# A change to a kernel

A Trainium2 kernel in raw Bass. Each change is traced through the code before it is run; then its result is given, and at the end why.

## The inputs

From the reference program:

~~~python
kernel_name = 'mk_gnn_resnorm_d4_gnn_r16_5ee241'
~~~

The reference program's inputs, by name, type and shape:

~~~text
x: float32 [6250, 16]
src: int32 [200000]
dst: int32 [200000]
edge_attr_16: float32 [200000, 16]
edge_attr_8: float32 [200000, 8]
edge_type_8: int32 [200000]
node_vec1: float32 [6250, 1]
L0_gnn_W_msg: float32 [16, 256]
L0_gnn_b_msg: float32 [256]
L0_gnn_W_attn: float32 [16, 256]
L0_gnn_b_attn: float32 [256]
L1_gnn_W1: float32 [8, 16, 16]
L1_gnn_root1: float32 [16, 16]
L1_gnn_b1: float32 [16]
L1_gnn_W2: float32 [8, 16, 16]
L1_gnn_root2: float32 [16, 16]
L1_gnn_b2: float32 [16]
L2_gnn_W_msg_tp: float32 [16, 8, 16]
L2_gnn_W_msg_lin: float32 [16, 16]
L2_gnn_W_upd_tp: float32 [16, 16, 16]
L2_gnn_W_upd_lin: float32 [16, 16]
L3_gnn_edge_w: float32 [3, 8, 256]
L3_gnn_edge_b: float32 [3, 256]
L3_gnn_root_w: float32 [3, 16, 16]
L3_gnn_root_b: float32 [3, 16]
L3_gnn_bn_gamma: float32 [2, 16]
L3_gnn_bn_beta: float32 [2, 16]
L3_gnn_pred_w: float32 [16, 16]
L3_gnn_pred_b: float32 [16]
~~~

## The kernel

This version passes the check below. Parts that the changes do not touch are left out, as marked.

~~~python
from contextlib import ExitStack
import concourse.bass as bass
from concourse import mybir
F32 = mybir.dt.float32
I32 = mybir.dt.int32
I16 = mybir.dt.int16
BF16 = mybir.dt.bfloat16
F32R = mybir.dt.float32r
ALU = mybir.AluOpType
ACT = mybir.ActivationFunctionType
X = mybir.AxisListType.X
N, D = 6250, 16
EDGES, E = 200000, 200704
NP, NJ, JT = 6272, 56, 49
CH, T = 128, 1568
# ... lines 16 to 18 left out
TB0, NB0 = 8, 196
# ... lines 20 to 25 left out
NG, HG = 24, 8
# ... lines 27 to 45 left out
    def at(self, n):
        return self.sem, n + self.base
# ... lines 48 to 56 left out
    def on(self, d):
        return Blk(self.i, self.k + d, self.n, self.tb, self.u)
    def count(self, per, more):
        return self.i * (self.u * per) + (self.k * per + more)
# ... lines 61 to 64 left out
def due(count):
    return not isinstance(count, int) or count > 0
# ... lines 67 to 87 left out
def program(nc, io, out):
    ctx = ExitStack()
    with ctx:
# ... lines 91 to 99 left out
        def dram(name, shape, dt=F32):
            return nc.dram_tensor(name, shape, dt, kind="Internal").ap()
        V, S, PE, PO, SP = nc.vector, nc.scalar, nc.tensor, nc.gpsimd, nc.sync
        table8 = dram("node_table8", (NP, 8 * D))
        table9 = dram("node_table9", (NP, 9 * D))
        sums = dram("running_sums", (E + 8, D))
# ... lines 106 to 122 left out
        before = sb("chain_mask", [CH, CH])
# ... lines 124 to 146 left out
        PS = ctx.enter_context(nc.psum_tensor("PS", [128, 8, 512], F32))
# ... lines 148 to 176 left out
        dst_c = io["dst"].rearrange("(p t) -> p t", p=CH)
        ea8_c = io["edge_attr_8"].rearrange("(p t) f -> p t f", p=CH)
        src_c = io["src"].rearrange("(p t) -> p t", p=CH)
        dst_blocks = io["dst"].rearrange("(b t) -> b t", t=32)
# ... lines 181 to 189 left out
        def setup_sync():
# ... lines 191 to 196 left out
            SP.dma_start(xn[:, 0:48, :], io["x"][0:6144, :].rearrange("(j p) f -> p j f", p=128)).then_inc(*x_in.up(16))
            SP.dma_start(xn[0:N - 6144, 48, :], io["x"][6144:N, :]).then_inc(*x_in.up(16))
# ... lines 199 to 367 left out
        idx = [sb(f"idx{k}", [CH, TB0], I32, L) for k in range(U0)]
        flb = [sb(f"flb{k}", [CH, TB0, 3], F32, L) for k in range(U0)]
        h = [sb(f"h{k}", [CH, TB0, D], F32, L) for k in range(U0)]
        efT = [sb(f"efT{k}", [128, 2, CH], F32, L) for k in range(U0)]
        M = [sb(f"M{k}", [CH, TB0, C2], F32, L) for k in TWO]
        ST = [sb(f"ST{k}", [CH, 2, TB0, C2], F32, L) for k in range(U0)]
        minus = sb("minus_ident", [128, 128], F32, L)
        e2 = sb("e2", [CH, TB0, C2], F32, L)
        PX = [sb(f"PX{k}", [CH, 2, TB0, C2], F32, L) for k in range(U0)]
        wa = PS[0:CH, 0:2, :].rearrange("p b (t c) -> p (b t) c", c=C2)
        wm = PS[0:CH, 2:4, :].rearrange("p b (t c) -> p (b t) c", c=C2)
        below = PS[0:CH, 4:8, :].rearrange("p b (t c) -> p (b t) c", c=C2)
        cf = [sb(f"cf{k}", [CH, C2], F32, L) for k in TWO]
        SEARCH_PER, SEARCH_TAIL, SEARCH_VECTOR_TAIL = 2, 16, 8
        SEARCH_2 = U0 * (SEARCH_TAIL - SEARCH_VECTOR_TAIL) + 2
        found = ExitStack()
        g2 = sb("lasts_got", [128, JT, LASTS], I32, found)
        g3 = g2[:, :, :].rearrange("p j c -> p (j c)")[:, 0:JT * 32].rearrange("p (j c) -> p j c", c=32)
        def search_pool(js):
            if js[0] == 0:
                PO.wait_ge(*full_up.next())
                PO.nop(nofuse=True)
            for j in js:
                PO.indirect_dma_start(g2[:, j, :], None, io["dst_lasts"],
                                      bass.IndirectOffsetOnAxis(ap=at_i[0][:, j:j + 1], axis=0)).then_inc(*lasts_in.up(16))
        def search_pool_2(js):
            if js[0] == 0:
                PO.wait_ge(*block_up.next())
                PO.nop(nofuse=True)
            for j in js:
                PO.indirect_dma_start(g3[:, j, :], None, dst_blocks,
                                      bass.IndirectOffsetOnAxis(ap=at_i[1][:, j:j + 1], axis=0)).then_inc(*block_in.up(16))
        def search_vector():
            at_most = g2[:, :, :].bitcast(F32)
            V.wait_ge(*lasts_in.next(16 * JT))
            V.tensor_tensor(at_most, g2[:, :, :], bc(nid[:, :], LASTS, 2), ALU.is_le).then_inc(*vd.up())
            V.wait_ge(*vd.now())
            V.tensor_reduce(at_f[:, :], at_most, X, ALU.add).then_inc(*vd.up())
            V.wait_ge(*vd.now())
            V.scalar_tensor_tensor(out=at_f[:, :], in0=full[:, :], scalar=float(LASTS), in1=at_f[:, :],
                                   op0=ALU.mult, op1=ALU.add).then_inc(*vd.up())
            V.wait_ge(*vd.now())
            V.tensor_scalar(at_f[:, :], at_f[:, :], float(E // 32 - 1), None, ALU.min).then_inc(*vd.up())
            V.wait_ge(*vd.now())
            V.tensor_copy(at_i[1][:, :], at_f[:, :]).then_inc(*block_up.up())
        def count_in_blocks():
            at_most = g3.bitcast(F32)
            V.wait_ge(*block_in.next(16 * JT))
            V.tensor_tensor(at_most, g3, bc(nid[:, :], 32, 2), ALU.is_le).then_inc(*vd.up())
            V.wait_ge(*vd.now())
            V.tensor_reduce(has[:, :], at_most, X, ALU.add).then_inc(*vd.up())
            V.wait_ge(*vd.now())
            V.scalar_tensor_tensor(out=upto[:, 1:], in0=at_f[:, :], scalar=32.0, in1=has[:, :],
                                   op0=ALU.mult, op1=ALU.add).then_inc(*v2t.up())
        def search_vector_2():
            V.wait_ge(*t2v.next())
            V.tensor_tensor(has[:, :], upto[:, 1:], PS[:, 0, 0:JT], ALU.is_gt).then_inc(*vd.up())
            V.tensor_scalar(at_f[:, :], upto[:, 1:], -1.0 - E, None, ALU.add).then_inc(*vd.up())
            V.tensor_scalar(begin_f[:, :], PS[:, 0, 0:JT], -float(SKIP), None, ALU.add).then_inc(*vd.up())
            V.tensor_copy(first_idx[:, :], first_of[:, :]).then_inc(*vd.up())
            V.wait_ge(*vd.now())
            V.tensor_tensor(at_f[:, :], at_f[:, :], has[:, :], ALU.mult).then_inc(*vd.up())
            V.tensor_tensor(begin_f[:, :], begin_f[:, :], has[:, :], ALU.mult).then_inc(*vd.up())
            V.wait_ge(*vd.now())
            V.tensor_scalar(begin_idx[:, :], begin_f[:, :], float(SKIP), None, ALU.add).then_inc(*vd.up())
            V.tensor_scalar(end_idx[:, 0:JT], at_f[:, :], float(E), None, ALU.add).then_inc(*vd.up())
            V.wait_ge(*vd.now())
        def search_tensor():
            PE.wait_ge(*v2t.next())
            PE.matmul(PS[:, 0, 0:JT], down[0][:, :], upto[:, 1:], start=True, stop=False)
            PE.matmul(PS[:, 0, 0:JT], down[1][:, :], upto[:, 0:JT], start=False, stop=True).then_inc(*t2v.up())
        l_clear, w_in = signal("l0_cleared"), signal("l0_weights")
        l_ix = four("l_ix")
        l_in, l_fl, l_g, l_st, l_ms = four("l_in"), four("l_fl"), four("l_g"), four("l_st"), four("l_ms")
        l_wa, l_wm, l_e2, l_fw, l_bw, l_a = sem("l_wa"), sem("l_wm"), sem("l_e2"), sem("l_fw"), sem("l_bw"), sem("l_a")
# ... lines 443 to 450 stand in the diff
        m_rows_c = m_rows.rearrange("(p t) c -> p t c", p=CH)
        def l0_first_vector():
            V.tensor_scalar(minus[:, :], ident[:, :], -1.0, None, ALU.mult).then_inc(*l_clear.up())
            V.memset(waug[:, :], 0.0).then_inc(*l_clear.up())
            V.memset(M[1][:, TB0 - 1, :], 0.0).then_inc(*l_clear.up())
            V.memset(ST[U0 - 1][:, :, TB0 - 1, :], 0.0).then_inc(*l_clear.up())
            V.wait_ge(*l_clear.now())
        def l0_first_sync():
            SP.wait_ge(*l_clear.next(4))
            for q in range(4):
                for o, w, b in ((0, "L0_gnn_W_attn", "L0_gnn_b_attn"), (C2, "L0_gnn_W_msg", "L0_gnn_b_msg")):
                    SP.dma_start(waug[32 * q:32 * q + D, o:o + C2], io[w]).then_inc(*w_in.up(16))
                    SP.dma_start(waug[32 * q + D:32 * q + D + 1, o:o + C2], io[b].rearrange("(a n) -> a n", a=1))\
                        .then_inc(*w_in.up(16))
            SP.wait_ge(*w_in.now())
        def l0_sync():
            def load_sources(b):
                if due(n := b.slot(16 * TB0, 0)):
                    SP.wait_ge(l_g[b.k], n)
                    SP.nop(nofuse=True)
                SP.dma_start(idx[b.k][:, :], src_c[:, b.cols()]).then_inc(l_ix[b.k], 16)
            def load_in(b):
                if due(n := b.on(-U0).count(2, 2)):
                    SP.wait_ge(l_wm, n)
                    SP.nop(nofuse=True)
                SP.dma_start(efT[b.k][:, :, :], io["edge_attr_16_t"][:, bass.ds(b.i * (2 * U0) + 2 * b.k, 2), :])\
                    .then_inc(l_in[b.k], 16)
            def load_fl(b):
                if due(n := b.on(-U0).count(TB0, TB0)):
                    SP.wait_ge(l_s, n)
                    SP.nop(nofuse=True)
                SP.dma_start(flb[b.k][:, :, :], flags[:, b.cols(), :]).then_inc(l_fl[b.k], 16)
            def store_sums(b):
                SP.wait_ge(l_s, b.count(TB0, TB0))
                SP.nop(nofuse=True)
                for c in TWO:
                    SP.dma_start(s_rows_c[c][:, b.cols(), :], ST[b.k][:, c, :, :]).then_inc(l_st[b.k], 16)
            def store_maxima(b):
                SP.wait_ge(l_bw, b.count(TB0 - 1, TB0 - 1))
                SP.nop(nofuse=True)
                SP.dma_start(m_rows_c[:, b.cols(), :], M[b.k % 2][:, :, :]).then_inc(l_ms[b.k], 16)
            def first(b):
                for k in range(3):
                    load_sources(b.on(k))
                load_in(b)
                load_fl(b)
                load_in(b.on(1))
            def body(b):
                if b.on(3).exists():
                    load_sources(b.on(3))
                if b.on(2).exists():
                    load_in(b.on(2))
                if b.on(1).exists():
                    load_fl(b.on(1))
                if b.on(-1).exists():
                    store_maxima(b.on(-1))
                if b.on(-2).exists():
                    store_sums(b.on(-2))
            def last(b):
                store_maxima(b)
                store_sums(b.on(-1))
                store_sums(b)
            loop(SP, body, NB0, TB0, first=first, last=last, u=U0)
            for k in range(U0):
                SP.wait_ge(l_st[k], 32 * NB0 // U0)
                SP.wait_ge(l_ms[k], 16 * NB0 // U0)
        def l0_pool():
            def gather(b):
                PO.wait_ge(l_ix[b.k], b.slot(16, 16))
                if due(n := b.on(-U0).count(1, 1)):
                    PO.wait_ge(l_t, n)
                    PO.nop(nofuse=True)
# ... lines 523 to 529 stand in the diff
                    n = U0 * b.i + b.k - (NB0 - U0 * SEARCH_TAIL)
                    if n < SEARCH_2 and SEARCH_PER * n < JT:
                        search_pool(range(SEARCH_PER * n, min(SEARCH_PER * n + SEARCH_PER, JT)))
                    m = n - SEARCH_2
                    if m >= 0 and SEARCH_PER * m < JT:
                        search_pool_2(range(SEARCH_PER * m, min(SEARCH_PER * m + SEARCH_PER, JT)))
            loop(PO, gather, NB0, TB0, u=U0, tail=SEARCH_TAIL)
# ... lines 537 to 581 stand in the diff
                for n in (3, 2, 1, 0):
                    less_maxima(b, n)
                search_tensor()
                weigh(b.on(-1), 1, 1)
                weigh(b, 0, 1)
                weigh(b, 1, 1)
            loop(PE, body, NB0, TB0, first=first, last=last, u=U0)
        def l0_scalar():
            def exp_half(b, half):
                S.wait_ge(l_le, b.count(2, 2 - half))
                if due(n := b.on(-U0).count(TB0, TB0)):
                    S.wait_ge(l_s, n)
# ... lines 594 to 604 stand in the diff
                act.then_inc(l_x, 1)
            loop(S, body, NB0, TB0, u=U0)
# ... lines 607 to 615 stand in the diff
            def forward(b, q):
# ... lines 617 to 630 stand in the diff
                if due(k := b.count(TB0 - 1, n)):
                    V.wait_ge(l_bw, k)
                V.scalar_tensor_tensor(out=m[:, q, :], in0=m[:, q + 1, :], scalar=flb[b.k][:, q, 2:3],
                                       in1=m[:, q, :], op0=ALU.add, op1=ALU.max).then_inc(l_bw, 1)
            def factor(b):
                V.wait_ge(l_bw, b.count(TB0 - 1, TB0 - 1))
                if due(n := b.on(-2).count(1, 1)):
                    V.wait_ge(l_q, n)
                V.scalar_tensor_tensor(out=cf[b.k % 2][:, :], in0=M[1 - b.k % 2][:, TB0 - 1, :],
                                       scalar=flb[b.k][:, 0, 0:1], in1=M[b.k % 2][:, 0, :],
                                       op0=ALU.add, op1=ALU.subtract).then_inc(l_a, 1)
            def exp_by_source(b):
                P = PX[b.k]
                V.wait_ge(l_ex, b.count(3, 3))
                if due(n := b.on(-U0).count(TB0, TB0)):
                    V.wait_ge(l_s, n)
                V.tensor_tensor(P[:, 1, 0:OWN, :].rearrange("p t (i o) -> p t i o", i=D),
                                P[:, 0, 0:OWN, :].rearrange("p t (i o) -> p t i o", i=D),
                                bc(h[b.k][:, 0:OWN, :], D, 3), ALU.mult).then_inc(l_t, 1)
            def carried(b):
                if due(n := b.slot(32, 0)):
                    V.wait_ge(l_st[b.k], n)
                V.wait_ge(l_ex, b.count(3, 3))
                if due(n := b.count(TB0, 0)):
# ... lines 655 to 678 stand in the diff
                if a:
                    backward(a, 0)
                if c:
# ... lines 682 to 688 stand in the diff
                    exp_by_source(c)
                if a:
                    backward(a, 3)
                if c:
# ... lines 693 to 717 stand in the diff
                    count_in_blocks()
            def last(b):
                backward(b, 0)
                carried(b.on(-1))
                backward(b, 1)
                exp_by_source(b.on(-1))
                for n in range(2, TB0 - 1):
                    backward(b, n)
                factor(b)
                for c in (b.on(-1), b):
# ... lines 728 to 739 stand in the diff
        l0_first_sync()
        nc.all_engine_barrier()
        l0_sync()
        l0_pool()
        l0_tensor()
        l0_scalar()
        l0_vector()
        nc.all_engine_barrier()
        found.close()
        end = TB0 - 1
        last_m, last_s = M[1][:, end, :], ST[U0 - 1][:, :, end, :]
        mT = [sb(f"mT{k}", [128, 3, CH + 1], F32, L) for k in TWO]
        w1 = sb("w1", [128, CH], F32, L)
        w2 = sb("w2", [128, CH], F32, L)
        rsc = sb("rsc", [128, CH], F32, L)
        inT = sb("inT", [128, 3, CH], F32, L)
        px = PX[0][:, :, :, :].rearrange("p a t c -> p (a t c)")
        carry, got, mt = px[:, 0:3 * C2], px[:, 3 * C2:6 * C2], px[:, 6 * C2:7 * C2]
        ea = px[:, 7 * C2:9 * C2].rearrange("p (a c) -> p a c", a=2)
        q_got, q_new, q_put = signal("rows_got"), signal("rows_merged"), signal("rows_put")
        def two_of(ap):
            return ap.rearrange("p (a c) -> p a c", a=2)
        def chain_tensor():
            for k in TWO:
                for c in range(3):
                    of = last_s[:, c - 1, 128 * k:128 * k + 128] if c else last_m[:, 128 * k:128 * k + 128]
                    PE.transpose(PS[:, c, 0:CH], of, ident[0:CH, 0:CH]).then_inc(*t2v.up())
                PE.wait_ge(*v2t.next(3))
                for c in range(3):
                    PE.transpose(PS[0:CH, 4 + c, 0:128], mT[k][:, c, 0:CH], ident[:, :]).then_inc(*t2v.up())
        def chain_scalar():
            for k in TWO:
                S.wait_ge(*v2s.next(2))
                S.activation(w1[:, :], w1[:, :], ACT.Exp).then_inc(*s2v.up())
                S.activation(w2[:, :], w2[:, :], ACT.Exp).then_inc(*s2v.up())
            S.wait_ge(*v2s.next(2))
            S.activation(ea[:, :, :], ea[:, :, :], ACT.Exp).then_inc(*s2v.up())
        def chain_pool():
            PO.indirect_dma_start(got[:, 0:C2], None, m_rows,
                                  bass.IndirectOffsetOnAxis(ap=patch_sum_src[:, 0:1], axis=0)).then_inc(*q_got.up(16))
            for c in TWO:
                PO.indirect_dma_start(got[:, C2 + c * C2:2 * C2 + c * C2], None, s_rows[c],
                                      bass.IndirectOffsetOnAxis(ap=patch_sum_src[:, 0:1], axis=0)).then_inc(*q_got.up(16))
            PO.wait_ge(*q_new.next())
            PO.nop(nofuse=True)
            for c in TWO:
                PO.indirect_dma_start(s_rows[c], bass.IndirectOffsetOnAxis(ap=patch_sum[:, 0:1], axis=0),
                                      got[:, C2 + c * C2:2 * C2 + c * C2], None, bounds_check=lim_s, oob_is_err=False)\
                    .then_inc(*q_put.up(16))
            PO.wait_ge(*q_put.now())
        def chain_vector():
            V.tensor_scalar(rsc[:, :], cc_row[:, :], BIG, -BIG, ALU.mult, ALU.add).then_inc(*vd.up())
            for k in TWO:
                V.memset(mT[k][:, :, :], 0.0).then_inc(*vd.up())
            for k in TWO:
                V.wait_ge(*t2v.next(3))
                V.wait_ge(*vd.now())
                V.tensor_copy(inT[:, :, :], PS[:, 0:3, 0:CH]).then_inc(*v2t.up())
                V.wait_ge(*v2t.now())
                V.tensor_tensor_scan(mT[k][:, 0, 1:], rsc[:, :], inT[:, 0, :], 0.0, ALU.add, ALU.max).then_inc(*vd.up())
# ... lines 800 to 835 left out
        def rows_pool():
            for k in range(7):
                for j in range(7):
                    for c in TWO:
                        PO.indirect_dma_start(rb[k][:, j, c * C2:c * C2 + C2], None, s_rows[c],
                                              bass.IndirectOffsetOnAxis(ap=end_idx[:, 7 * k + j:7 * k + j + 1], axis=0))\
                            .then_inc(r_in[k], 16)
        def rows_vector():
            for k in range(7):
                js = slice(7 * k, 7 * k + 7)
# ... lines 846 to 905 left out
        def times_tensor(more=False):
            PE.wait_ge(*bd_up.next())
            PE.wait_ge(*xT_up.next())
            for k in range(7):
                mm = PE.matmul(PS[:, 2 + k // 4, 128 * (k % 4):128 * (k % 4) + 128],
                               xT[:, 128 * k:128 * k + 128], blockdiag[:, :, :].rearrange("p g o -> p (g o)"), start=(not more or k % 4 == 0), stop=not more)
            mm.then_inc(*prod_up.up())
        def carried_tensor():
            for g in range(NPG):
                PE.wait_ge(*node_up.next())
                for j in range(4 * g, min(4 * g + 4, JT)):
                    mm = PE.matmul(prod_ps[:, D * j:D * j + D], node_of[g % 3][:, 128 * (j % 4):128 * (j % 4) + 128], carried[:, :],
                                   start=False, stop=(j in (31, JT - 1)))
                mm.then_inc(*node_used.up())
# ... lines 920 to 955 left out
        more = sb("more", [CH, 2, 8], F32, L)
# ... lines 957 to 966 left out
        def coef_sync():
            SP.dma_start(tyi[:, :], io["edge_type_8"].rearrange("(p t) -> p t", p=CH)).then_inc(*ty_in.up(16))
# ... lines 969 to 993 left out
        def coef_vector():
# ... lines 995 to 1013 left out
            for k, (row, of) in enumerate(((fr, last_of), (fr, first_of), (lr, last_of), (lr, first_of))):
                V.tensor_scalar(q_[k][:, :], row[:, :], of[:, 0:1], None, ALU.is_equal).then_inc(*vd.up())
# ... lines 1016 to 1156 left out
        def expand_tensor(R, x, wide):
# ... lines 1158 to 1160 left out
            for k in range(7):
# ... lines 1162 to 1164 left out
                for q in range(4):
                    mm = PE.matmul(PS[:, at + q, 0:2 * R * D], xT[:, 128 * k:128 * k + 128],
                                   wide[:, 2 * q:2 * q + 2, :].rearrange("p s n -> p (s n)"))
                mm.then_inc(*tab_ps.up())
# ... lines 1169 to 1195 left out
        def conv(no, name, edge, weights, always=None):
            L, early, expanding = ExitStack(), ExitStack(), ExitStack()
            both = always is not None
            R = 9 if both else 8
# ... lines 1200 to 1205 left out
            yr, yg, run, turned, kp, hot_ = [], [], [], [], [], []
# ... lines 1207 to 1217 left out
            def buffers():
                for k in TWO:
# ... lines 1220 to 1223 left out
                    turned.append(sb(f"{name}turned{k}", [CH, TBC, D], F32, L))
# ... lines 1225 to 1228 left out
            LAG = 2 if both else 1
# ... lines 1230 to 1240 left out
            def rows(b, half, from_):
                return from_[some(b, NG + 16 * half, 16), :].rearrange("(a t) c -> a (t c)", a=1).to_broadcast([128, 2048])
            def load_low(b, half):
                if not make:
                    return
                if due(n := b.on(-1).count(4 * KT, 2 * KT * half + 2 * KT)):
                    SP.wait_ge(*h_oh.at(n))
                    SP.nop(nofuse=True)
                SP.dma_start(rb2[half][:, :], rows(b, half, pick_b)).then_inc(h_rb[half].sem, 16)
            def load_high(b, half):
                if due(n := groups(b.on(-1), 4 * half + 4)):
                    SP.wait_ge(*h_mk.at(n))
                    SP.nop(nofuse=True)
                for h in TWO:
                    of = pick_a[h, some(b, NG + 16 * half, 16), :].rearrange("(a t) c -> a (t c)", a=1)
                    SP.dma_start(ra[half][64 * h:64 * h + 64, :], of.to_broadcast([64, 2048])).then_inc(h_ra[half].sem, 16)
# ... lines 1257 to 1269 left out
            def conv_sync():
                def store_sums(b):
                    SP.wait_ge(*c_tp.at(b.count(1, 1)))
                    SP.nop(nofuse=True)
                    SP.dma_start(sums_c[:, b.cols(), :], turned[b.k][:, :, :]).then_inc(c_st[b.k].sem, 16)
                def first(b):
                    for half in TWO:
                        load_low(b.on(1), half)
                        load_high(b.on(1), half)
# ... lines 1279 to 1293 left out
            def conv_pool():
                def gather(b):
# ... lines 1296 to 1300 left out
                    for q in range(NG):
# ... lines 1302 to 1307 left out
                        PO.indirect_dma_start(to, None, table, bass.IndirectOffsetOnAxis(ap=ix[b.k][:, q:q + 1], axis=0))\
                            .then_inc(c_g[b.k].sem, 16)
                loop(PO, gather, **LOOP)
            def conv_tensor():
                def pick_rows(b, q, m0, m1):
# ... lines 1313 to 1316 left out
                    for m in range(m0, m1):
# ... lines 1318 to 1321 left out
                        mm = PE.matmul(PS[:, 4 + q % 2, :], parts[:, n % 2, n // 2, :],
                                       hot_[q % 2][:, n // 2, :], start=(m == 0), stop=(m == PICKS - 1))
                    if m0 < m1 == PICKS:
                        mm.then_inc(h_g.sem, 1)
                def weigh_rows(b, q):
# ... lines 1327 to 1329 left out
                    for r in range(4):
                        mm = PE.matmul(weighed(q)[:, r, 0:R * D], mx[q % (1 + LAG)][:, 128 * r:128 * r + 128],
                                       every[:, 0:R, :].rearrange("p r o -> p (r o)"))
                    mm.then_inc(h_sel.sem, 1)
# ... lines 1334 to 1364 left out
            def conv_scalar():
# ... lines 1366 to 1384 left out
                def turn(b):
# ... lines 1386 to 1388 left out
                    S.activation(turned[b.k][:, :, :], run[b.k][:, :, :].rearrange("p f t -> p t f"), ACT.Copy)\
# ... lines 1390 to 1416 left out
            def conv_vector():
# ... lines 1418 to 1444 left out
                def scale_picked(b, q):
# ... lines 1446 to 1450 left out
                    ts = slice(NG - Y0 + 4 * q, NG - Y0 + 4 * q + 4)
                    V.tensor_tensor(yg[b.k][:, ts, 0:8 * D].rearrange("p t (r o) -> p t r o", r=8),
                                    weighed(q)[:, :, 0:8 * D].rearrange("p t (r o) -> p t r o", r=8),
                                    bc(co[b.k][:, ts, :], D, 3), ALU.mult).then_inc(c_pr.sem, 1)
                def scale_gathered(b, n):
                    ts = slice(4 * n, 4 * n + 4)
# ... lines 1457 to 1459 left out
                    prods = yg[b.k][:, ts, 0:8 * D].rearrange("p t (r o) -> p t r o", r=8)
                    V.tensor_tensor(prods, prods, bc(co[b.k][:, ts, :], D, 3), ALU.mult).then_inc(c_sc.sem, 1)
                def halve(b, ts, width):
                    y = yg[b.k]
                    V.tensor_tensor(y[:, ts, 0:width], y[:, ts, 0:width], y[:, ts, width:2 * width], ALU.add)\
                        .then_inc(c_tr.sem, 1)
                def by_feature(b, ts):
                    return run[b.k][:, :, ts].rearrange("p f t -> p t f")
# ... lines 1468 to 1472 left out
                def add_both(b, k):
# ... lines 1474 to 1476 left out
                    elif k in (6, 7, 8, 9, 14, 15, 16):
# ... lines 1478 to 1482 left out
                        halve(b, slice(8 * n, 8 * n + 8), 4 * D)
                    elif k in (10, 11, 17, 18):
                        n = k - 10 if k < 12 else k - 15
                        V.wait_ge(*c_tr.at(b.count(NTR, (2, 4, 9, 10)[n])))
                        halve(b, slice(14 * n, 14 * n + 14), 2 * D)
                    elif k in (12, 19):
                        n = (k - 12) // 7
                        V.wait_ge(*c_tr.at(b.count(NTR, 6 + 6 * n)))
                        halve(b, slice(28 * n, 28 * n + 28), D)
                    elif k in (13, 20):
# ... lines 1493 to 1499 left out
                        ts = slice(28 * n, 28 * n + 28)
                        V.tensor_tensor(by_feature(b, ts), y[:, ts, 0:D], y[:, ts, 8 * D:], ALU.add).then_inc(c_msg.sem, 1)
# ... lines 1502 to 1505 left out
                def add_typed(b, k):
                    y = yg[b.k]
                    if k == 0:
                        V.wait_ge(*c_g[b.k].at(b.slot(16 * NG, 16 * NG)))
                        run_free(b)
                        V.tensor_tensor(by_feature(b, slice(0, NG)), yr[b.k][:, :, :], bc(norm[:, some(b, 0, NG)], D, 2),
                                        ALU.mult).then_inc(c_msg.sem, 1)
                    elif k < 5:
                        V.wait_ge(*c_pr.at(groups(b, 2 * k)))
                        halve(b, slice(8 * k - 8, 8 * k), 4 * D)
                    elif k < 7:
                        n = k - 5
                        V.wait_ge(*c_tr.at(b.count(NTR, 2 + 2 * n)))
                        halve(b, slice(16 * n, 16 * n + 16), 2 * D)
                    elif k == 7:
                        V.wait_ge(*c_tr.at(b.count(NTR, 6)))
                        V.tensor_tensor(by_feature(b, slice(NG, TBC)), y[:, :, 0:D], y[:, :, D:2 * D], ALU.add)\
# ... lines 1523 to 1587 left out
            def ends_pool():
                for j in range(JT):
                    PO.indirect_dma_start(agg[:, j, :], None, sums,
                                          bass.IndirectOffsetOnAxis(ap=end_idx[:, j:j + 1], axis=0)).then_inc(s_agg, 16)
            def prepare():
# ... lines 1593 to 1596 left out
                for half in TWO:
                    load_low(b, half)
                    load_high(b, half)
# ... lines 1600 to 1651 left out
        def begin_pool():
            PO.wait_ge(*x_done.now())
            PO.nop(nofuse=True)
            for j in range(JT):
                PO.indirect_dma_start(x_first, bass.IndirectOffsetOnAxis(ap=begin_idx[:, j:j + 1], axis=0), xn[:, j, :], None,
# ... lines 1657 to 1659 left out
            PO.indirect_dma_start(chunk_x[:, :], None, x_rows, bass.IndirectOffsetOnAxis(ap=first_idx[:, 0:1], axis=0))\
                .then_inc(*x_put.up(16))
            PO.wait_ge(*x_put.now())
        def conv_by_source(wide):
            L = ExitStack()
            G, HT, HX = TB // 4, TB // 2, TB // 4
            GX = HX * D
# ... lines 1667 to 1693 left out
            dst_cols = io["dst"].rearrange("(p t) -> p t", p=CH)
# ... lines 1695 to 1742 left out
            def m_pool():
                def gather(b):
# ... lines 1745 to 1748 left out
                    for q in range(HT):
                        PO.indirect_dma_start(yg[b.k][:, q, :], None, table8,
                                              bass.IndirectOffsetOnAxis(ap=ix[b.k][:, q:q + 1], axis=0)).then_inc(m_g[b.k], 16)
                loop(PO, gather, NB, TB)
            def m_tensor():
                def turn_x(b):
# ... lines 1755 to 1757 left out
                    for h in TWO:
                        mm = PE.transpose(x_ps[:, 128 * h:128 * h + 128],
                                          xs[:, HX * h:HX * h + HX, :].rearrange("p t f -> p (t f)"), ident[:, :])
                    mm.then_inc(c_turn, 1)
                def rows_of(b, h):
# ... lines 1763 to 1766 left out
                    for t0, t1 in ((0, 4), (4, HX)):
                        mm = PE.matmul(y_ps(h)[:, t0 * 128:t1 * 128], xt[0:GX, h, :],
                                       wide[0:GX, t0:t1, :].rearrange("p t n -> p (t n)"))
                    mm.then_inc(c_y, 1)
                def spread(b, q):
                    PE.wait_ge(c_lhs, b.count(G, q + 1))
                    for two in TWO:
                        j = 2 * q + two
                        PE.wait_ge(c_wd, b.count(2 * G, j + 1))
                        for r in TWO:
                            for part in TWO:
                                for k in TWO:
                                    mm = PE.matmul(PS[:, 6 + k, 0:A7 // 2], lhs[(G * b.k + q) % 2][:, 2 * two + r, part, :],
                                                   hr[(2 * G * b.k + j) % 4][:, r, k * A7 // 2:(k + 1) * A7 // 2],
                                                   start=False, stop=False)
                        mm.then_inc(c_ag, 1)
# ... lines 1783 to 1855 left out
            def m_vector():
# ... lines 1857 to 1860 left out
                def carry_on(b):
# ... lines 1862 to 1871 left out
                    row = xr[b.k][:, :, :].rearrange("p f t -> p (f t)")
                    V.tensor_tensor_scan(row, kx[b.k][:, :, :].rearrange("p f t -> p (f t)"), row, 0.0, ALU.mult, ALU.add)\
                        .then_inc(c_fill, 1)
                def weigh(b, h):
                    if h == 0:
                        V.wait_ge(m_co[b.k], b.slot(16, 16))
                    if h < 2:
                        V.wait_ge(c_y, b.count(2, h + 1))
                        ts = slice(HT + HX * h, HT + HX * h + HX)
                        rows = y_ps(h).rearrange("p (t r o) -> p t r o", t=HX, r=8)
                    else:
                        V.wait_ge(m_g[b.k], b.slot(16 * HT, 16 * HT))
                        ts = slice(0, HT)
                        rows = yg[b.k][:, ts, :].rearrange("p t (r o) -> p t r o", r=8)
                    V.tensor_tensor(yg[b.k][:, ts, :].rearrange("p t (r o) -> p t r o", r=8), rows,
                                    bc(co[b.k][:, ts, :], D, 3), ALU.mult).then_inc(c_pr, 1)
# ... lines 1888 to 1914 left out
                def by_group(b, q):
# ... lines 1916 to 1920 left out
                    ts = slice(4 * q, 4 * q + 4)
                    V.tensor_tensor(lhs[(G * b.k + q) % 2][:, :, :, :].rearrange("p t r (a f) -> p (t r) a f", a=8),
                                    bc(mhl[b.k][:, ts, :, :].rearrange("p t r f -> p (t r) f"), 8, 2),
                                    bc(mkb[b.k][:, ts, :].rearrange("p t (r a) -> p (t r) a", r=2), D, 3), ALU.mult).then_inc(c_lhs, 1)
                def first(b):
                    carry_on(b)
                def body(b):
                    pv = b.on(-1) if b.on(-1).exists() else None
                    for q in range(G):
# ... lines 1930 to 1934 left out
                        if q in (0, 1, 2):
                            weigh(b, q)
# ... lines 1937 to 2012 left out
        def log_softmax_scalar():
            S.wait_ge(*soft_up.next())
            S.activation(tn[:, :, :], hn[:, :, :], ACT.Exp).then_inc(*exp_up.up())
# ... lines 2016 to 2018 left out
        typed_convs = [conv(n, f"r{n}", coefs, io["L1_gnn_" + W].rearrange("r i o -> i r o")) for n, W in enumerate(("W1", "W2"))]
        for n, (root, bias) in enumerate((("root1", "b1"), ("root2", "b2"))):
# ... lines 2021 to 2035 left out
            times_sync(io["L1_gnn_" + root])
            row_sync(io["L1_gnn_" + bias])
# ... lines 2038 to 2052 left out
        wide2 = expand_nodes("e2", xn, io["L2_gnn_W_msg_tp"], hold)
# ... lines 2054 to 2059 left out
        def update_sync():
            SP.dma_start(wu[:, :, :], io["L2_gnn_W_upd_tp"].rearrange("(a i) h k -> (i h) a k", a=2)).then_inc(*wu_in.up(16))
            times_sync(io["L2_gnn_W_msg_lin"])
            times_sync(io["L2_gnn_W_upd_lin"])
# ... lines 2064 to 2092 left out
        def update_tensor():
            PE.wait_ge(*wu_in.next(16))
            for n in range(STEPS + 1):
                if n < STEPS:
# ... lines 2097 to 2099 left out
                    for k in range(4):
                        mm = PE.transpose(turned_ps(n)[:, 128 * k:128 * k + 128], zu[n % 4][:, 128 * k:128 * k + 128], ident[:, :])
                    mm.then_inc(*zu_turned.up())
                if n:
                    PE.wait_ge(zt_up.sem, zt_at + n)
                    for k in range(4):
                        mm = PE.matmul(PS[:, 4 + k // 2, (n - 1) * D:n * D], zuT[(n - 1) % 4][:, k, :], wu[:, k % 2, :],
                                       start=(k % 2 == 0), stop=(k % 2 == 1))
                    mm.then_inc(*zu_used.up())
# ... lines 2109 to 2167 left out
        both_convs = [conv(2 + n, f"c{n}", ea8_c, io["L3_gnn_edge_w"][n, :, :].rearrange("j (i o) -> i j o", i=D),
                           io["L3_gnn_edge_b"][n, :].rearrange("(i o) -> i o", i=D)) for n in range(3)]
        for n in range(3):
            prepare, expand, whole = both_convs[n]
            if n == 0:
                prepare()
            expand(h3)
            whole()
            if n < 2:
                both_convs[n + 1][0]()
            times_sync(io["L3_gnn_root_w"][n, :, :])
            row_sync(io["L3_gnn_root_b"][n, :])
            turn_tensor(h3)
            times_tensor(more=True)
            aggregate_vector(2 + n)
            carried_tensor()
            if n < 2:
                row_sync(io["L3_gnn_bn_gamma"][n, :])
                batchnorm_vector()
                batchnorm_tensor()
                batchnorm_scalar()
                row_sync(io["L3_gnn_bn_beta"][n, :])
            relu_vector()
            h3 = hn
        done = signal("x_done")
        stored = again(pick_out)
        def predict_vector():
            turn_vector()
            times_vector()
            V.wait_ge(*row_up.next(16))
            V.tensor_tensor(hn[:, :, :], prod_ps.rearrange("p (j f) -> p j f", f=D), bc(row_b[:, :], NJ, 1), ALU.add)\
                .then_inc(*vd.up())
            layernorm_vector(xn, hn)
            V.wait_ge(*vd.now())
            V.nop().then_inc(*done.up())
        def predict_sync():
            times_sync(io["L3_gnn_pred_w"])
            row_sync(io["L3_gnn_pred_b"])
            SP.wait_ge(*done.next())
            SP.nop(nofuse=True)
            SP.dma_start(out[0:6144, :].rearrange("(j p) f -> p j f", p=128), xn[:, 0:48, :]).then_inc(*stored.up(16))
            SP.dma_start(out[6144:N, :], xn[0:N - 6144, 48, :]).then_inc(*stored.up(16))
            SP.wait_ge(*stored.now())
        predict_vector()
        predict_sync()
        turn_tensor(hn)
        times_tensor()
        layernorm_scalar()
NAMES = ['x', 'src', 'dst', 'edge_attr_16', 'edge_attr_8', 'edge_type_8',
         'L0_gnn_W_msg', 'L0_gnn_b_msg', 'L0_gnn_W_attn', 'L0_gnn_b_attn',
         'L1_gnn_W1', 'L1_gnn_root1', 'L1_gnn_b1', 'L1_gnn_W2', 'L1_gnn_root2', 'L1_gnn_b2',
         'L2_gnn_W_msg_tp', 'L2_gnn_W_msg_lin', 'L2_gnn_W_upd_tp', 'L2_gnn_W_upd_lin',
         'L3_gnn_edge_w', 'L3_gnn_edge_b', 'L3_gnn_root_w', 'L3_gnn_root_b',
         'L3_gnn_bn_gamma', 'L3_gnn_bn_beta', 'L3_gnn_pred_w', 'L3_gnn_pred_b']
def kernel(**inputs):
    import numpy as np
    import concourse.bacc as bacc
    from concourse.bass_utils import run_bass_kernel_spmd
    nc = bacc.Bacc("TRN2", target_bir_lowering=False, num_devices=1)
    arrays, io = {}, {}
    filler = {"src": 0, "dst": N, "edge_attr_16": 0, "edge_attr_8": 0, "edge_type_8": 0}
    for name in NAMES:
        arr = np.asarray(inputs[name])
        if name in filler:
            rest = np.full((E - EDGES,) + arr.shape[1:], filler[name], arr.dtype)
# ... lines 2233 to 2239 stand in the diff
        if name == "dst":
            lasts = np.ascontiguousarray(arr[31::32].reshape(CH, LASTS))
            arrays["in_dst_lasts"] = lasts
            io["dst_lasts"] = nc.dram_tensor("in_dst_lasts", lasts.shape, mybir.dt.from_np(lasts.dtype), kind="ExternalInput").ap()
        arrays["in_" + name] = arr
        io[name] = nc.dram_tensor("in_" + name, arr.shape, mybir.dt.from_np(arr.dtype), kind="ExternalInput").ap()
    out = nc.dram_tensor("out", (N, D), F32, kind="ExternalOutput").ap()
    program(nc, io, out)
    r = run_bass_kernel_spmd(nc, [arrays], core_ids=[0])
    return r.results[0]["out"]
~~~

## The check

Each version is built for the chip and then run in the instruction-level simulator with its race detector on. The run must end, and the outputs must be finite and agree with the reference within bounds. A version can fail by a data race, a semaphore race, a deadlock, NaN or inf, wrong values, a read of memory that it has not written, or a refusal by the build. The simulator fills memory that was never written with NaN and refuses most reads of bytes that still belong to an earlier tile.

## Change 1, to the kernel above

~~~diff
--- before.py
+++ after.py
@@ -443,8 +443,6 @@
         l_le = sem("l_le")
         l_x = sem("l_x")
         OWN = 4
-        def at(q):
-            return 2 * (q % 4) + q // 4
         l_ex, l_t, l_p, l_q, l_s = sem("l_ex"), sem("l_t"), sem("l_p"), sem("l_q"), sem("l_s")
         lim_s = PO.to_reg(E - 1)
         s_rows_c = [r[0:E, :].rearrange("(p t) c -> p t c", p=CH) for r in s_rows]
@@ -523,7 +521,7 @@
                     PO.wait_ge(l_x, n)
                 PO.nop(nofuse=True)
                 for q in range(TB0):
-                    PO.indirect_dma_start(h[b.k][:, at(q), :], None, io["x"],
+                    PO.indirect_dma_start(h[b.k][:, q, :], None, io["x"],
                                           bass.IndirectOffsetOnAxis(ap=idx[b.k][:, q:q + 1], axis=0))\
                         .then_inc(l_g[b.k], 16)
                 if isinstance(b.i, int) and b.i > 0:
@@ -537,45 +535,45 @@
         def l0_tensor():
             def weigh(b, half, message):
                 if message:
-                    if due(m := b.count(2, half)):
+                    if due(m := b.count(4, 2 * half)):
                         PE.wait_ge(l_p, m)
                 else:
                     PE.wait_ge(l_in[b.k], b.slot(16, 16))
-                    if due(m := b.count(2, 1 - half)):
+                    if due(m := b.count(2, half)):
                         PE.wait_ge(l_e2, m)
-                for q in (2 * half, 2 * half + 1, 2 * half + 4, 2 * half + 5):
-                    row = 32 * (q % 4)
-                    mm = PE.matmul((wm if message else wa)[:, at(q) - 4 * half, :], efT[b.k][row:row + D + 1, q // 4, :],
+                for q in range(4 * half, 4 * half + 4):
+                    row = 32 * (q // 2)
+                    mm = PE.matmul((wm if message else wa)[:, q - 4 * half, :], efT[b.k][row:row + D + 1, q % 2, :],
                                    waug[row:row + D + 1, C2 * message:C2 * message + C2])
                 mm.then_inc(l_wm if message else l_wa, 1)
             def put_back(b, n):
-                PE.wait_ge(l_e2, b.count(2, 2 - n // 2))
+                PE.wait_ge(l_e2, b.count(2, 1 + n // 2))
                 if due(m := b.on(-1).count(3, 2 - n // 2)):
                     PE.wait_ge(l_ex, m)
                 PE.matmul(PS[0:CH, 4 + n, :], ident[:, :], e2[:, 2 * n:2 * n + 2, :], start=True, stop=False)
             def less_maxima(b, n):
-                PE.wait_ge(l_bw, b.count(TB0 - 1, TB0 - 1 - n))
-                mm = PE.matmul(PS[0:CH, 4 + n, :], minus[:, :], M[b.k % 2][:, n::4, :], start=False, stop=True)
+                PE.wait_ge(l_bw, b.count(TB0 - 1, TB0 - 1 - 2 * n))
+                mm = PE.matmul(PS[0:CH, 4 + n, :], minus[:, :], M[b.k % 2][:, 2 * n:2 * n + 2, :], start=False, stop=True)
                 if n % 2 == 0:
                     mm.then_inc(l_le, 1)
             def first(b):
-                weigh(b, 1, 0)
+                weigh(b, 0, 0)
             def body(b):
                 a = b.on(-1) if b.on(-1).exists() else None
                 c = b.on(-2) if b.on(-2).exists() else None
-                weigh(b, 0, 0)
                 if a:
                     less_maxima(a, 3)
-                if c:
-                    weigh(c, 1, 1)
+                weigh(b, 1, 0)
                 if a:
                     less_maxima(a, 2)
                     less_maxima(a, 1)
                     less_maxima(a, 0)
-                for n in (3, 2, 1, 0):
+                if c:
+                    weigh(c, 1, 1)
+                for n in range(4):
                     put_back(b, n)
                 if b.on(1).exists():
-                    weigh(b.on(1), 1, 0)
+                    weigh(b.on(1), 0, 0)
                 if a:
                     weigh(a, 0, 1)
             def last(b):
@@ -594,11 +592,13 @@
                 S.activation(PX[b.k][:, 0, 4 * half:4 * half + 4, :], below[:, 4 * half:4 * half + 4, :], ACT.Exp).then_inc(l_ex, 1)
             def body(b):
                 exp_half(b, 1)
-                exp_half(b, 0)
-                S.wait_ge(l_a, b.count(1, 1))
-                S.activation(cf[b.k % 2][:, :], cf[b.k % 2][:, :], ACT.Exp).then_inc(l_ex, 1)
-                S.wait_ge(l_ex, b.count(3, 3))
                 for t in range(OWN, TB0):
+                    if t == OWN:
+                        S.wait_ge(l_ex, b.count(3, 1))
+                    if t == OWN + 1:
+                        exp_half(b, 0)
+                        S.wait_ge(l_a, b.count(1, 1))
+                        S.activation(cf[b.k % 2][:, :], cf[b.k % 2][:, :], ACT.Exp).then_inc(l_ex, 1)
                     for i in range(D):
                         act = S.activation(PX[b.k][:, 1, t, D * i:D * i + D], PX[b.k][:, 0, t, D * i:D * i + D], ACT.Copy,
                                            scale=h[b.k][:, t, i:i + 1])
@@ -607,9 +607,9 @@
         def l0_vector():
             def logits(b, half):
                 ts = slice(4 * half, 4 * half + 4)
-                if half == 1:
+                if half == 0:
                     V.wait_ge(l_g[b.k], b.slot(16 * TB0, 16 * TB0))
-                V.wait_ge(l_wa, b.count(2, 2 - half))
+                V.wait_ge(l_wa, b.count(2, 1 + half))
                 V.tensor_tensor(e2[:, ts, :].rearrange("p t (i o) -> p t i o", i=D),
                                 wa[:, :, :].rearrange("p t (i o) -> p t i o", i=D),
                                 bc(h[b.k][:, ts, :], D, 3), ALU.mult).then_inc(l_e2, 1)
@@ -617,14 +617,16 @@
                 m = M[b.k % 2]
                 if q == 0:
                     V.wait_ge(l_fl[b.k], b.slot(16, 16))
-                    V.wait_ge(l_e2, b.count(2, 2))
+                    V.wait_ge(l_e2, b.count(2, 1))
                     if due(n := (b2 := b.on(-2)).slot(16, 16)):
                         V.wait_ge(l_ms[b2.k], n)
+                if q == 4:
+                    V.wait_ge(l_e2, b.count(2, 2))
                 if due(n := b.count(TB0, q)):
                     V.wait_ge(l_fw, n)
                 prev = m[:, q - 1, :] if q else M[1 - b.k % 2][:, TB0 - 1, :]
                 V.scalar_tensor_tensor(out=m[:, q, :], in0=prev, scalar=flb[b.k][:, q, 0:1],
-                                       in1=e2[:, at(q), :], op0=ALU.add, op1=ALU.max).then_inc(l_fw, 1)
+                                       in1=e2[:, q, :], op0=ALU.add, op1=ALU.max).then_inc(l_fw, 1)
             def backward(b, n):
                 q, m = TB0 - 2 - n, M[b.k % 2]
                 V.wait_ge(l_fw, b.count(TB0, TB0))
@@ -655,24 +657,24 @@
                     V.wait_ge(l_s, n)
                 V.tensor_tensor(ST[b.k][:, :, 0, :], ST[(b.k - 1) % U0][:, :, TB0 - 1, :],
                                 bc(cf[b.k % 2][:, :], 2, 1), ALU.mult).then_inc(l_q, 1)
-            def messages(b, half):
-                ts = slice(4 * half, 4 * half + 4)
+            def messages(b, n):
+                ts = slice(2 * n, 2 * n + 2)
                 P = PX[b.k]
                 V.wait_ge(l_t, b.count(1, 1))
-                if half:
+                if n == 2:
                     V.wait_ge(l_x, b.count(1, 1))
-                V.wait_ge(l_wm, b.count(2, half + 1))
-                V.tensor_tensor(P[:, 1, ts, :], wm[:, :, :], P[:, 1, ts, :], ALU.mult).then_inc(l_p, 1)
+                V.wait_ge(l_wm, b.count(2, n // 2 + 1))
+                V.tensor_tensor(P[:, 1, ts, :], wm[:, 2 * (n % 2):2 * (n % 2) + 2, :], P[:, 1, ts, :], ALU.mult).then_inc(l_p, 1)
             def sum_step(b, q):
                 s, P = ST[b.k], PX[b.k]
-                V.wait_ge(l_p, b.count(2, 1 if q < 2 else 2))
+                V.wait_ge(l_p, b.count(4, q // 2 + 1))
                 if q == 0:
                     V.wait_ge(l_q, b.count(1, 1))
-                    V.tensor_tensor(s[:, :, 0, :], s[:, :, 0, :], P[:, :, at(0), :], ALU.add).then_inc(l_s, 1)
+                    V.tensor_tensor(s[:, :, 0, :], s[:, :, 0, :], P[:, :, 0, :], ALU.add).then_inc(l_s, 1)
                 else:
                     V.wait_ge(l_s, b.count(TB0, q))
                     V.scalar_tensor_tensor(out=s[:, :, q, :], in0=s[:, :, q - 1, :], scalar=flb[b.k][:, q, 1:2],
-                                           in1=P[:, :, at(q), :], op0=ALU.mult, op1=ALU.add).then_inc(l_s, 1)
+                                           in1=P[:, :, q, :], op0=ALU.mult, op1=ALU.add).then_inc(l_s, 1)
             def body(b):
                 a = b.on(-1) if b.on(-1).exists() else None
                 c = b.on(-2) if b.on(-2).exists() else None
@@ -682,7 +684,7 @@
                     carried(c)
                 if a:
                     backward(a, 1)
-                logits(b, 1)
+                logits(b, 0)
                 if a:
                     backward(a, 2)
                 if c:
@@ -693,25 +695,42 @@
                     messages(c, 0)
                 if a:
                     backward(a, 4)
-                logits(b, 0)
+                if c:
+                    sum_step(c, 0)
                 if a:
                     backward(a, 5)
                 if c:
-                    sum_step(c, 0)
+                    sum_step(c, 1)
                 if a:
                     backward(a, 6)
                 forward(b, 0)
                 if a:
                     factor(a)
                 if c:
-                    sum_step(c, 1)
+                    messages(c, 1)
                 forward(b, 1)
                 if c:
-                    messages(c, 1)
-                for q in range(2, TB0):
-                    forward(b, q)
-                    if c:
-                        sum_step(c, q)
+                    sum_step(c, 2)
+                forward(b, 2)
+                if c:
+                    sum_step(c, 3)
+                forward(b, 3)
+                logits(b, 1)
+                if c:
+                    messages(c, 2)
+                forward(b, 4)
+                if c:
+                    sum_step(c, 4)
+                forward(b, 5)
+                if c:
+                    sum_step(c, 5)
+                    messages(c, 3)
+                forward(b, 6)
+                if c:
+                    sum_step(c, 6)
+                forward(b, 7)
+                if c:
+                    sum_step(c, 7)
                 if isinstance(b.i, int) and b.i == NB0 // U0 - SEARCH_VECTOR_TAIL and b.k == 0:
                     search_vector()
                 if isinstance(b.i, int) and b.i == NB0 // U0 - 1 and b.k == U0 - 1:
@@ -728,12 +747,10 @@
                     if c.k == b.k:
                         exp_by_source(c)
                         carried(c)
-                    messages(c, 0)
-                    sum_step(c, 0)
-                    sum_step(c, 1)
-                    messages(c, 1)
-                    for q in range(2, TB0):
-                        sum_step(c, q)
+                    for n in range(4):
+                        messages(c, n)
+                        sum_step(c, 2 * n)
+                        sum_step(c, 2 * n + 1)
             loop(V, body, NB0, TB0, last=last, u=U0, head=2, tail=SEARCH_VECTOR_TAIL)
             search_vector_2()
         l0_first_vector()
@@ -2233,7 +2250,7 @@
             arr = np.concatenate([arr, rest])
         if name == "edge_attr_16":
             turned = np.zeros((T // 4, 4, 32, CH), arr.dtype)
-            turned[:, :, 0:D, :] = arr.reshape(CH, T // 4, 4, D).transpose(1, 2, 3, 0)
+            turned[:, :, 0:D, :] = arr.reshape(CH, T // 8, 4, 2, D).transpose(1, 3, 2, 4, 0).reshape(T // 4, 4, D, CH)
             turned[:, :, D, :] = 1
             name, arr = "edge_attr_16_t", turned.reshape(T // 4, 128, CH).transpose(1, 0, 2)
         arr = np.ascontiguousarray(arr)
~~~

### Trace

1. Hunks in order.
- `at(q)` removed; slots of `h`, `e2`, `PX`, `wa`, `wm` become natural order.
- Pool gather writes `h[:, q, :]`.
- `weigh`: new `l_p` and `l_e2` counts, new q range, `row = 32 * (q // 2)`, `efT` index `q % 2`; outputs in PSUM banks 0-1 (`wa`) and 2-3 (`wm`).
- `put_back`, `less_maxima`: new `l_e2` and `l_bw` counts, `M` slice `2n:2n+2`, banks 4-7.
- PE `first` and `body` reordered; half 0 first.
- Scalar body: `exp_half(b, 0)` and the `cf` Exp move inside the t loop; `l_ex` wait is 1.
- `logits`, `forward`: `l_g`, `l_wa`, `l_e2` counts.
- `messages` becomes four calls (`l_p` four a block); `sum_step` follows.
- Vector `body` and `last` reordered.
- Host layout of `edge_attr_16_t`.

2. Layout. New host: t = 8a + 2g + s, order (a, s, g, f, p), so index 2a + s, row group g. `efT[32g.., s]` holds q = 2g + s; the code reads row `32 * (q // 2)`, index `q % 2`. These agree.

3. PSUM banks in `weigh`. The `NAMES` weights `L0_gnn_W_attn` and `L0_gnn_W_msg` have width `C2`; `wa` is two banks of 512 viewed as `(b t) c`, and `V.tensor_tensor` splits c as `(i o)` with i = D beside `wa[:, :, :]` of four slots, so C2 = 256, two slots a bank. Old code, half 0: q = 0, 1, 4, 5 give rows 0, 32, 0, 32 and slots 0, 2, 1, 3: bank 0 gets row tile 0 twice, bank 1 row tile 32 twice. New code, half 0: q = 0..3, rows 0, 0, 32, 32, slots 0..3: bank 0 row 0, bank 1 row 32. Half 1: rows 64, 64, 96, 96, same banks. Within one call no bank is shared by two row tiles. The Trainium skill, "PSUM — Partial Sum Buffer", states that different row tiles may not write one bank at the same time, so successive calls on one bank need a semaphore path.

4. Across calls, `wa`. `weigh(b, 1, 0)` waits `l_e2 >= b.count(2, 1)`: `logits(b, 0)` done, which waited `l_wa >= count(2, 1)`. `weigh(b+1, 0, 0)` waits `count(2, 0)` of b+1 = 2b+2: `logits(b, 1)` done. Block 0: first `due(0)` false, then 1, then 2. `logits` waits `l_wa` 1 + half, matching PE order. `l_wa` rides on the last matmul; the Trainium skill, "TensorE: Matmul & The Clock Gate", states that matmuls complete in program order. Closed.

5. `wm`. `weigh(c, 1, 1)` waits `l_p >= count(4, 2)`: `messages(c, 0)` and `(c, 1)` have read both banks. `weigh(a, 0, 1)` waits 4a: all four of a-1. `messages(b, n)` waits `l_wm >= count(2, n // 2 + 1)`. Both directions ordered.

6. Banks 4-7. `put_back(b, n)` waits `l_e2` 1 for n = 0, 1 and 2 for n = 2, 3, matching `e2` slots. It waits `l_ex` of b-1 at 2 for n = 0, 1 and 1 for n = 2, 3; Scalar increments in order half 1, half 0, `cf`, so banks 6-7 are freed at 1 and 4-5 at 2. `less_maxima(b, n)` reads `M` slots 2n, 2n+1; slot q is written by `backward` n' = 6 - q, count 7 - q. Needed: 7 - 2n. n = 3: 1; n = 0: 7. Slot 7 comes through `backward`'s `l_fw` wait. `l_le` increments after n = 2 (banks 7, 6) and n = 0, matching `exp_half`'s `2 - half`.

7. Does `backward(a, 1)` write `M` while `less_maxima(a, 3)` reads it? It writes slot 5, reads slot 6; PE reads 6, 7. Disjoint from the write.

8. Reuse of `e2`, a single buffer. `logits(b+1, 0)` writes slots 0-3, read by `put_back(b, 0..1)` and `forward(b, 0..3)`. It waits `l_wa` from `weigh(b+1, 0, 0)`, which follows all `put_back(b, n)` on PE: closed by matmul order. The forwards: `backward(b, 0)` waits `l_fw` full first. `logits(b+1, 1)` follows likewise. Closed.

9. Reuse of `M[b % 2]`. `forward(b, 0)` writes slot 0 of the buffer read by `less_maxima(b-2, n)` in PE body b-1. `logits(b, 0)` waited on `weigh(b, 0, 0)`, later in that PE body, and `forward(b, 0)` waits `l_e2` for it. `factor(c)` read the same buffer on Vector earlier, unchanged in position. `forward(b, 4)` waits `l_e2` 2.

10. Scalar. Copies for t = 4..7 read `PX[:, 0, t]`, written by `exp_half(b, 1)`, waited by `l_ex >= count(3, 1)`. They write `PX[:, 1, 4..7]`; `l_x` on the last, waited in `messages` n = 2; n = 3 follows that wait. The scale reads `h[b]`: `l_le` descends from `put_back`, `l_e2`, `logits`, `l_g`. The `cf[b % 2]` Exp waits `l_a`; `carried` waits `l_ex` 3; `factor` waits `l_q` of b-2. The pool's `l_x` wait on `h` reuse has its count in a line left out.

11. Deadlock, steady trip b. Vector: `carried(c)` needs Scalar c's third `l_ex`, which needs `l_le` of c (PE body b-1) and `factor(c)` (Vector body b-1): earlier. `logits(b, 0)` needs `weigh(b, 0, 0)`, in PE body b-1 after `put_back(b-1)`, which needs `l_ex` of b-2 at 2 and `logits(b-1, 1)`: available. `messages(c, 0)` needs `weigh(c, 0, 1)`, end of PE body b-1, needing `l_p` of b-3, from Vector body b-1. PE body b: `less_maxima(a, 3)` needs `backward(a, 0)`; `weigh(b, 1, 0)` needs `logits(b, 0)`; `less_maxima(a, 0)` needs `backward(a, 6)`; `weigh(c, 1, 1)` needs `messages(c, 1)`. On Vector `logits(b, 1)` and `messages(c, 2)` come after all of these. `messages(c, 2)` needs `l_x` of c: Scalar only. No cycle.

12. Last trip. PE `last`: `less_maxima` 3..0 need all backwards of Vector `last`, which pass `carried(b-1)` needing `l_le` of b-1, from PE body b. `search_tensor` needs `count_in_blocks`, done in Vector's final body. It writes bank 0; `logits(b, 1)` read `wa` before `put_back(b, 2)` passed its `l_e2` wait. `weigh(b-1, 1, 1)` needs `messages(b-1, 1)`, which need only `weigh(b-1, 0, 1)` from PE body b. `weigh(b, 0, 1)` needs four of b-1; `weigh(b, 1, 1)` needs `messages(b, 1)`. Each is met in turn.

13. Vector neighbours. `sum_step(q)` reads slot q, waits `l_p` q // 2 + 1: messages n = q // 2. `messages` overwrites `P[:, 1]` after `l_t` or `l_x`. `sum_step(c, 0)` waits `l_q`. `efT` reload waits `l_wm` two of b-U0, unchanged in meaning. Counters each have one incrementing engine. Each `messages` has one PSUM input, one bank, while PE writes no `wm` bank (step 5).

14. Values. Slots are natural everywhere: `h`, `e2`, `M`, `below`, `PX`; `exp_by_source` covers 0..3, Scalar 4..7.

15. Weighing. No fault was found on the printed lines. The riskiest new access is `weigh(c, 1, 1)` overwriting `wm` from other row tiles while the split `messages` read it, closed by `PE.wait_ge(l_p, m)` at `count(4, 2 * half)`. The version is expected to pass.

Verdict before the run: it passes the check (chance of passing: 88 in 100).

### Result

The version passed the check. It also gave the right result on a Trainium2 chip.

## Why change 1 passed

A near version failed with a data race:

~~~text
PsumBankConflict: PSUM bank conflict (core 0): PE WRITE(PS) and the earlier PE WRITE(PS) both use PSUM bank 0, partitions 0-31, and nothing orders them: the earlier instruction is PE instruction #43 and engine PE is only synchronized with PE instructions through #42. PSUM collision: two Tensor Engine matmuls from different row tiles (stationary operands at SBUF partitions 0 and 32, tiling mode 32x128) write the same PSUM bank quadrant (partitions 0-127 and 0-127) without ordering. The PE array runs different row tiles of one tiling mode concurrently; on trn2 this is NRT error 1004 (PSUM_COLLISION) at 4 or more fp32 columns per matmul and silently wrong sums at 1-2 columns.
[cut]
~~~

From that version to this one:

~~~diff
--- before.py
+++ after.py
@@ -543,6 +543,6 @@
                         PE.wait_ge(l_e2, m)
                 for q in range(4 * half, 4 * half + 4):
-                    row = 32 * (q % 4)
-                    mm = PE.matmul((wm if message else wa)[:, q - 4 * half, :], efT[b.k][row:row + D + 1, q // 4, :],
+                    row = 32 * (q // 2)
+                    mm = PE.matmul((wm if message else wa)[:, q - 4 * half, :], efT[b.k][row:row + D + 1, q % 2, :],
                                    waug[row:row + D + 1, C2 * message:C2 * message + C2])
                 mm.then_inc(l_wm if message else l_wa, 1)
@@ -2251,5 +2251,5 @@
         if name == "edge_attr_16":
             turned = np.zeros((T // 4, 4, 32, CH), arr.dtype)
-            turned[:, :, 0:D, :] = arr.reshape(CH, T // 4, 4, D).transpose(1, 2, 3, 0)
+            turned[:, :, 0:D, :] = arr.reshape(CH, T // 8, 4, 2, D).transpose(1, 3, 2, 4, 0).reshape(T // 4, 4, D, CH)
             turned[:, :, D, :] = 1
             name, arr = "edge_attr_16_t", turned.reshape(T // 4, 128, CH).transpose(1, 0, 2)
~~~

The weak point is the four back-to-back matmuls in `weigh`. With `at(q)` gone, output slot `q - 4 * half` is in natural order. `wa` and `wm` each hold four slots in two banks, so slots 0 and 1 share a bank. The Trainium skill, "PSUM — Partial Sum Buffer", states the rule, and the message agrees: different row tiles must not write one bank unordered. `row = 32 * (q // 2)` keeps it: half 0 gives rows 0, 0, 32, 32 and half 1 gives 64, 64, 96, 96, one row tile per bank in each call. The host reshape `(CH, T // 8, 4, 2, D)` puts edge q at row group `q // 2`, index `q % 2`, to match.

The near version kept `row = 32 * (q % 4)`: rows 0, 32, 64, 96 for slots 0 to 3. Its first `weigh(b, 0, 0)` writes bank 0 from partitions 0 and 32, which fits the message; #43 and its successor are likely q = 0 and 1. The original had that line too, but q = 0, 1, 4, 5 through `at(q)` went to slots 0, 2, 1, 3, pairing equal rows. Across calls the `l_e2` and `l_p` waits order the change of row tile.

The trace in hindsight. The forecast was right. Step 3 decided it: rows 0, 0, 32, 32 over slots 0..3, the very pairing that the near version broke; steps 2, 4 and 5 closed the layout and the reuse of banks across calls. One statement was false: step 10 put the pool's `l_x` count in a left-out line, but `if due(n := b.on(-U0).count(1, 1)):` is printed and sets the `n` of both the `l_t` and the `l_x` wait. Step 3 inferred C2 = 256, whose definition is left out; the message, with row tiles 0 and 32 both in bank 0, fits two slots a bank. That count fits, since Scalar increments `l_x` once a block; the `last` bodies that step 12 uses are printed in full between the kernel and the diff.

To carry over. When a change reorders the PSUM output slots of small-K matmuls whose operands start at different 32-partition rows, list row and bank for each consecutive matmul. Each bank quadrant must see one row tile of a tiling mode until a wait or an explicit drain orders the next.
